# A change to a kernel

A Trainium2 kernel in raw Bass. Each change is traced through the code before it is run; then its result is given, and at the end why.

## The inputs

From the reference program:

~~~python
kernel_name = 'mk_conv_attn_hybrid_d2_conv_nchw512_r4_2ff3ba'
~~~

The reference program's inputs, by name, type and shape:

~~~text
x: float32 [16, 128, 32, 32]
L0_conv_width: float32 []
L0_conv_damp: float32 []
L1_attn_W_q: float32 [128, 128]
L1_attn_W_k: float32 [128, 128]
L1_attn_W_v: float32 [128, 128]
L1_attn_W_out: float32 [128, 128]
L1_ffn_gfc1_w: float32 [128, 128]
L1_ffn_gfc1_b: float32 [128]
L1_ffn_gfc2_w: float32 [8, 128]
L1_ffn_gfc2_b: float32 [8]
L1_ffn_W1: float32 [512, 128]
L1_ffn_b1: float32 [512]
L1_ffn_W2: float32 [128, 512]
L1_ffn_b2: float32 [128]
L1_ffn_ln_g: float32 [128]
L1_ffn_ln_b: float32 [128]
L1_ffn_tv_W1: float32 [8, 512, 128]
L1_ffn_tv_b1: float32 [8, 512]
L1_ffn_tv_W2: float32 [8, 128, 512]
L1_ffn_tv_b2: float32 [8, 128]
L1_ffn_tv_ln_g: float32 [8, 128]
L1_ffn_tv_ln_b: float32 [8, 128]
~~~

## The kernel

This version passes the check below. Parts that the changes do not touch are left out, as marked.

~~~python
from contextlib import ExitStack
import numpy as np
import concourse.bass as bass
from concourse import mybir
F32 = mybir.dt.float32
F16 = mybir.dt.float16
BF16 = mybir.dt.bfloat16
ALU = mybir.AluOpType
ACT = mybir.ActivationFunctionType
AX = mybir.AxisListType
B, C, T = 16, 128, 1024
P = 128
TILES = T // P
NT = B * TILES
HALF = 4
NHALF = NT // HALF
NH, DH = 8, 16
VW = DH + 1
NP = NH // 2
F, E = 512, 8
FC = F // P
# ... lines 22 to 26 left out
NG = B // GB
FI = P // E
FO = F // FI
DO = C // FI
BW = F * C // P
# ... lines 32 to 48 stand in the diff
                    ("hidden_2", 0), ("hidden_hi_2", 0), ("finish", 3)]
FFN_VECTOR_ORDER = [("copy_z", 0), ("stats", 2), ("hidden_lo_0", 1), ("hidden_lo_2", 1), ("add_up", 3),
                    ("mean_var", 2), ("add_eps", 2), ("hidden_hi_1", 0), ("copy_w2", 0), ("shift", 2),
                    ("hidden_hi_3", 0), ("hidden_lo_1", 0), ("hidden_lo_3", 0)]
FFN_GPSIMD_ORDER = [("rsqrt", 2), ("gain", 2)]
def before(stage, other):
    names = [name for name, _ in TENSOR_ORDER]
    skew = dict(TENSOR_ORDER)
    return skew[other] - skew[stage] + (0 if names.index(other) < names.index(stage) else 1)
_COLS = [("cas", P), ("ident", P), ("maskneg", P), ("blk", 2 * VW), ("delta", FI), ("delta2", FI),
         ("onehot", B), ("pos", 1), ("fmask", 1), ("nodc", 1), ("lncoef", P), ("mhalf", HALF)]
# ... lines 60 to 92 left out
def build(nc, d):
    top = ExitStack()
    with top:
        def sb(ctx, name, shape, dt=F32):
            return ctx.enter_context(nc.sbuf_tensor(name, shape, dt))
        def sem(name):
            return top.enter_context(nc.semaphore(name))
        kc = sb(top, "consts", [P, NCONST])
        identb = sb(top, "ident_bf16", [P, P], BF16)
        identh = sb(top, "ident_f16", [P, P], F16)
# ... lines 103 to 130 left out
        s_const = sem("const_loaded")
        s_scal = sem("scalars_loaded")
        s_wts = sem("square_weights_loaded")
        s_small = sem("small_weights_loaded")
        NSMALL = 16 * (1 + 8 + 2 + E)
        s_inv = sem("inverse_ready")
        s_wtr = sem("weights_turned")
        s_wtc = sem("turned_weights_copied")
        x_loaded = [sem(f"x_loaded_{i}") for i in range(2)]
        ones_set = sem("ones_set")
        t1_stored = [sem(f"t1_stored_{i}") for i in range(TILES // 2)]
        ln_done, g2_ready = sem("merged_ln_done"), sem("gate2_ready")
        s_base = sem("base_weights_loaded")
        s_bhi = sem("base_hi_ready")
        s_blo = sem("base_lo_ready")
        base_stored = sem("base_parts_stored")
        base_placed = sem("base_rows_placed")
        s_dch = sem("setup_vector_chain")
        s_ach = sem("setup_scalar_chain")
        s_pch = sem("setup_tensor_chain")
        s_gch = sem("setup_gpsimd_chain")
        early = ExitStack()
        with ExitStack() as su:
            xf = sb(early, "x_f32", [P, 2, HALF * P])
            pk = sb(early, "qk_parts", [P, 4, 2, NH, 4 * DH], F16)
            vp = sb(early, "v_parts", [P, 8, NH, 2 * DH + 1], F16)
            sone = sb(early, "state_ones", [P, NP, 2 * VW])
            yt = sb(early, "t1", [P, TILES, C])
# ... lines 159 to 162 left out
            bwh = sb(early, "base_ffn_hi", [P, 2, BW], F16)
            bwl = sb(early, "base_ffn_lo", [P, 2, BW], F16)
# ... lines 165 to 172 left out
            pa = su.enter_context(nc.psum_tensor("setup_psum", [P, 8, 512], F32))
            SQ = ["L1_attn_W_q", "L1_attn_W_k", "L1_attn_W_v", "L1_attn_W_out", "L1_ffn_gfc1_w"]
            with nc.Block() as block:
                @block.sync
                def _(sp):
                    sp.dma_start(kc[:, :], d["consts"]).then_inc(s_const, 16)
                    sp.dma_start(wid[:, :], d["L0_conv_width"].partition_broadcast(P)).then_inc(s_scal, 16)
                    sp.dma_start(dmp[:, :], d["L0_conv_damp"].partition_broadcast(P)).then_inc(s_scal, 16)
                    for i, name in enumerate(SQ):
                        sp.dma_start(wsq[:, i, :], d[name]).then_inc(s_wts, 16)
# ... lines 183 to 185 left out
                    for i, name in enumerate(("W1", "W2")):
                        flat = d["L1_ffn_" + name].rearrange("a b -> (a b)").rearrange("(p w) -> p w", p=P)
                        sp.dma_start(bw[:, i, :], flat).then_inc(s_base, 16)
# ... lines 189 to 241 left out
                def _(pool):
# ... lines 243 to 245 left out
                    for pair in range(TILES // 2):
                        nc.gpsimd.memset(yt[:, 2 * pair, 0:1], 0.0).then_inc(t1_stored[pair], 16)
                    nc.gpsimd.memset(sone[:, :, :], 1.0)
                    nc.gpsimd.memset(pk[:, :, :, :, :], 0.0)
                    nc.gpsimd.memset(vp[:, :, :, DH:DH + 1], VS).then_inc(ones_set, 1)
                @block.scalar
                def _(act):
# ... lines 253 to 255 left out
                    nc.scalar.activation(bwh[:, :, :], bw[:, :, :], ACT.Copy, scale=WS).then_inc(s_bhi, 1)
                @block.tensor
                def _(pe):
# ... lines 259 to 262 left out
                    for i in range(5):
                        last = nc.tensor.transpose(pa[:, 2 + i // 4, (i % 4) * 128:(i % 4) * 128 + 128], wsq[:, i, :],
                                                   ident)
                    last.then_inc(s_wtr, 1)
# ... lines 267 to 273 left out
        with early, ExitStack() as pa_:
            xh = sb(pa_, "x_hi", [P, 2, HALF * P], F16)
            xl = sb(pa_, "x_lo", [P, 2, HALF * P], F16)
            eq = sb(pa_, "exp_qk", [P, 4, 2 * C])
            rq = sb(pa_, "relu_qk", [P, 4, 2 * C])
            qk = sb(pa_, "qk_f32", [P, 4, 2 * C])
            qkT = sb(pa_, "qkT_parts", [P, 4, 2, NP, P], F16)
            ah = sb(pa_, "scores_hi", [P, 2, NH * P], F16)
            al = sb(pa_, "scores_lo", [P, 2, NH * P], F16)
            sm = sb(pa_, "state_f32", [P, 2, NP, 2 * VW])
            sp2 = sb(pa_, "state_parts", [P, 4, 2, NP, 2 * VW], F16)
            o_ = sb(pa_, "attn_out", [P, 2, C])
            oT = sb(pa_, "attn_outT", [P, 2, C])
            z_ = sb(pa_, "z", [P, 2, C])
            st = sb(pa_, "stats1", [P, 4, 16])
            st2 = sb(pa_, "stats2", [P, 4, 16])
            dn = sb(pa_, "denominators", [P, 2, 2, NH])
            gjunk = sb(pa_, "gate_hidden", [P, P])
# ... lines 292 to 298 stand in the diff
            p_m2 = pa_.enter_context(nc.psum_tensor("p_m2", [P, 512], F32))
# ... lines 300 to 315 stand in the diff
                    eng.wait_ge(s, value)
            def batch(stages, b, old=True, new=True):
                for slot in range(TILES):
                    for k, stage_ in stages:
                        t = slot - k
                        if t >= 0 and new:
                            stage_(b, t)
                        elif t < 0 and old:
                            stage_(b - 1, t + TILES)
            def run(eng, order, stages):
                stages = [(skew, stages[name]) for name, skew in order]
                batch(stages, 0, old=False)
                with eng.Fori(1, B) as b:
                    batch(stages, b)
                batch(stages, B, new=False)
            def cap(n):
                return min(n, NT) if isinstance(n, int) else n
# ... lines 333 to 361 stand in the diff
                        sp.dma_start(dst[0:E, :], d["L1_ffn_" + tvn]).then_inc(s_small, 16)
                        sp.dma_start(dst[E:E + 1, :], d["L1_ffn_" + base].unsqueeze(0)).then_inc(s_small, 16)
                    sp.dma_start(gf1b[:, :], d["L1_ffn_gfc1_b"].unsqueeze(1)).then_inc(s_small, 16)
                    sp.dma_start(gf2b[:, :], d["L1_ffn_gfc2_b"].unsqueeze(1)).then_inc(s_small, 16)
# ... lines 366 to 387 stand in the diff
                def _(pe):
                    mm = nc.tensor.matmul
                    banks = [{"conv": (bn1,), "out_project": (t1_ready,), "gate": (gate_ready,)},
                             {"turn_out": (oT_ready,), "turn_z": (zhi_ready, zlo_ready)}]
                    def bank_read(stage, n):
                        uses = [u for u in banks if stage in u][0]
                        order = [name for name, _ in TENSOR_ORDER if name in uses]
                        previous = order[order.index(stage) - 1]
                        assert TILES - dict(TENSOR_ORDER)[stage] - before(stage, previous) + 1 > 0
                        if isinstance(n, int):
# ... lines 398 to 403 left out
                    def conv(b, t):
                        n = TILES * b + t
                        hf, j = t // HALF, t % HALF
                        if j % 2 == 0:
                            pe.wait_ge(xh_ready, TILES // 2 * b + t // 2 + 1)
                            pe.wait_ge(xl_ready, TILES // 2 * b + t // 2 + 1)
# ... lines 410 to 414 left out
                    def project(b, t):
                        n = TILES * b + t
                        hf, j = t // HALF, t % HALF
                        if j % 2 == 0:
                            pe.wait_ge(xh_ready, TILES // 2 * b + t // 2 + 1)
                            pe.wait_ge(xl_ready, TILES // 2 * b + t // 2 + 1)
                        at_least(pe, exp_ready, n)
                        at_least(pe, relu_ready, n)
                        at_least(pe, vlo_ready, n)
# ... lines 424 to 426 left out
                        mm(p_in[:, :], xl[:, hf, cols], wh[:, C:4 * C], start=False, stop=True).then_inc(in_done, 1)
                    def state(b, t):
                        if t == TILES - 1:
# ... lines 430 to 436 stand in the diff
                            pe.wait_ge(ones_set, 1)
                        at_least(pe, sm_ready, (TILES - 1) * b + t)
                        for a in range(NP):
                            kk = pk[:, t % 4, 1, 2 * a:2 * a + 2, :].rearrange("p h c -> p (h c)")
                            mm(sbank[:, a, :], kk, vp[:, t, 2 * a:2 * a + 2, 0:VW],
                               start=(t == 0 and a == 0), stop=False, skip_group_check=True)
                            last = mm(sbank[:, a, :].rearrange("p (h w) -> p h w", w=VW)[:, :, 0:DH], kk,
# ... lines 444 to 464 stand in the diff
                            mm(bank, identb[:, :], maskb[:, :].unsqueeze(1).broadcast_to([P, NP, P]),
                               start=True, stop=False, skip_group_check=True)
                            for a in range(NP):
                                last = mm(bank[:, a * P:(a + 1) * P],
                                          qkT[r:r + 64, t % 4, 1, a, :], qkT[r:r + 64, t % 4, 0, a, :],
                                          start=False, stop=True, skip_group_check=True)
                            last.then_inc(sc_done[eo], 1)
                        return stage_
                    def values(b, t):
# ... lines 474 to 478 left out
                        if t:
                            pe.wait_ge(sp_ready, (TILES - 1) * b + t)
                        for h in range(NH):
# ... lines 482 to 487 left out
                            last = mm(num[:, h, :], lo, vp[:, t, h, 0:VW], start=False, stop=True,
                                      skip_group_check=True)
                        if t:
                            for a in range(NP):
                                for part in range(2):
                                    last = mm(p_o[:, 2 * VW * a:2 * VW * (a + 1)], qkT[:, t % 4, 0, a, :],
                                              sp2[:, (t - 1) % 4, part, a, :], start=False, stop=True,
                                              skip_group_check=True)
                        last.then_inc(av_done, 1)
                    def turn_out(b, t):
# ... lines 498 to 511 left out
                    def turn_z(b, t):
                        n = TILES * b + t
                        pe.wait_ge(z_ready, n + 1)
                        bank_read("turn_z", n)
                        nc.tensor.transpose(p_m2[:, P:2 * P], z_[:, t % 2, :], ident).then_inc(zt_done, 1)
                    def gate(b, t):
                        n = TILES * b + t
                        pe.wait_ge(zhi_ready, n + 1)
                        pe.wait_ge(zlo_ready, n + 1)
                        bank_read("gate", n)
                        g = p_m1[:, P:2 * P]
                        hi, lo = zh[:, bass.ds(n * P, P)], zl[:, bass.ds(n * P, P)]
                        mm(g, gfh[:, :], hi, start=True, stop=False)
# ... lines 525 to 531 stand in the diff
                    pe.wait_ge(exp_ready, NT)
                    pe.wait_ge(relu_ready, NT)
                    pe.wait_ge(vlo_ready, NT)
                    pe.wait_ge(s_small, NSMALL)
# ... lines 536 to 540 left out
                def _(act):
                    def split_x(b, t):
# ... lines 543 to 550 left out
                        nc.scalar.activation(xh[:, hf, cols], xf[:, hf, cols], ACT.Copy).then_inc(xh_ready, 1)
                    def tv_hi(b, t):
                        if t:
                            return
                        act.wait_ge(ones_set, 1)
# ... lines 556 to 558 left out
                    def read_t1(b, t):
# ... lines 560 to 564 left out
                        nc.scalar.activation(yt[:, t, :], p_m1[:, 0:P], ACT.Copy, scale=1.0 / WSI).then_inc(t1_ready, 1)
                    def v_hi(b, t):
# ... lines 567 to 570 left out
                        nc.scalar.activation(vp[:, t, :, 0:DH],
                                             p_in[:, 2 * C:3 * C].rearrange("p (h i) -> p h i", i=DH),
                                             ACT.Copy, scale=st[:, t % 4, 8:9]).then_inc(vhi_ready, 1)
                    def exp_qk(b, t):
# ... lines 575 to 580 left out
                    def relu_qk(b, t):
# ... lines 582 to 584 left out
                        at_least(act, qk_ready, n - 3)
                        nc.scalar.activation(rq[:, t % 4, :], p_in[:, 0:2 * C], ACT.Relu, scale=st[:, t % 4, 8:9])\
                            .then_inc(relu_ready, 1)
                    def copy_out(b, t):
                        n = TILES * b + t
# ... lines 590 to 602 stand in the diff
                            at_least(act, av_done, n - 1)
                            act.wait_ge(sc_done[eo], n + 1)
                            cols = slice(eo * 512, (eo + 1) * 512)
                            nc.scalar.activation(ah[:, t % 2, cols], p_a[:, cols], ACT.Relu).then_inc(ahi_ready[eo], 1)
                        return stage_
                    def z_hi(b, t):
                        n = TILES * b + t
                        act.wait_ge(ones_set, 1)
                        act.wait_ge(zt_done, n + 1)
                        nc.scalar.activation(zh[:, bass.ds(n * P, P)], p_m2[:, P:2 * P], ACT.Copy).then_inc(zhi_ready, 1)
                    def gate_relu(b, t):
                        n = TILES * b + t
                        if isinstance(n, int) and n == 0:
                            act.wait_ge(s_small, NSMALL)
                        act.wait_ge(ones_set, 1)
                        act.wait_ge(gt_done, n + 1)
# ... lines 619 to 625 stand in the diff
                def _(dve):
                    def stats1(b, t):
                        n = TILES * b + t
                        dve.wait_ge(conv_done, n + 1)
                        nc.vector.bn_stats(st[:, t % 4, 0:6], p_m1[:, 2 * P:3 * P]).then_inc(bn1, 1)
                    def mean_var1(b, t):
                        n = TILES * b + t
                        dve.wait_ge(ones_set, 1)
                        dve.wait_ge(bn1, n + 1)
                        nc.vector.bn_aggr(st[:, t % 4, 6:8], st[:, t % 4, 0:6]).then_inc(mv1, 1)
                    def tv_lo(b, t):
# ... lines 637 to 640 left out
                        nc.vector.scalar_tensor_tensor(tv[1][:, :, cols], tvs[:, :, :], WS, tv[0][:, :, cols],
                                                       ALU.mult, ALU.subtract).then_inc(tv_split, 1)
# ... lines 643 to 647 left out
                    def eps2(b, t):
                        n = TILES * b + t
                        dve.wait_ge(mv2, n + 1)
                        nc.vector.tensor_scalar(st2[:, t % 4, 9:10], st2[:, t % 4, 7:8], EPS, None, ALU.add)\
                            .then_inc(ve2, 1)
                    def v_lo(b, t):
# ... lines 654 to 657 left out
                        nc.vector.scalar_tensor_tensor(
                            vp[:, t, :, VW:VW + DH], p_in[:, 2 * C:3 * C].rearrange("p (h i) -> p h i", i=DH),
                            st[:, t % 4, 8:9], vp[:, t, :, 0:DH], ALU.mult, ALU.subtract).then_inc(vlo_ready, 1)
                    def make_qk(b, t):
                        n = TILES * b + t
                        dve.wait_ge(exp_ready, n + 1)
                        dve.wait_ge(relu_ready, n + 1)
# ... lines 665 to 680 stand in the diff
                        m = (TILES - 1) * b + t
                        dve.wait_ge(su_done, m + 1)
                        at_least(dve, sp_ready, m if t == 0 else m - 1)
                        nc.vector.tensor_tensor(sm[:, t % 2, :, :], sbank,
                                                kcol("blk").unsqueeze(1).broadcast_to([P, NP, 2 * VW]), ALU.mult)\
                            .then_inc(sm_ready, 1)
                    def scores_lo(eo):
                        def stage_(b, t):
                            n = TILES * b + t
                            at_least(dve, av_done, n - 1)
                            dve.wait_ge(ahi_ready[eo], n + 1)
                            cols = slice(eo * 512, (eo + 1) * 512)
                            nc.vector.scalar_tensor_tensor(al[:, t % 2, cols], p_a[:, cols], 0.0, ah[:, t % 2, cols],
                                                           ALU.max, ALU.subtract).then_inc(alo_ready[eo], 1)
                        return stage_
                    def denominator(b, t):
                        n = TILES * b + t
                        dve.wait_ge(av_done, n + 1)
# ... lines 699 to 711 left out
                    def stats2(b, t):
                        n = TILES * b + t
                        dve.wait_ge(t1_ready, n + 1)
                        nc.vector.bn_stats(st2[:, t % 4, 0:6], yt[:, t, :]).then_inc(bn2, 1)
                    def mean_var2(b, t):
                        n = TILES * b + t
                        dve.wait_ge(ones_set, 1)
                        dve.wait_ge(bn2, n + 1)
                        nc.vector.bn_aggr(st2[:, t % 4, 6:8], st2[:, t % 4, 0:6]).then_inc(mv2, 1)
                    def z_lo(b, t):
                        n = TILES * b + t
                        dve.wait_ge(zhi_ready, n + 1)
                        cols = bass.ds(n * P, P)
                        nc.vector.tensor_tensor(zl[:, cols], p_m2[:, P:2 * P], zh[:, cols], ALU.subtract)\
                            .then_inc(zlo_ready, 1)
                    dve.wait_ge(s_bhi, 1)
# ... lines 728 to 734 stand in the diff
                        "z_lo": z_lo})
                    dve.wait_ge(ln_done, 1)
                    nc.vector.tensor_copy(gf2T[:, :], p_in[:, 0:E]).then_inc(g2_ready, 1)
                    nc.vector.tensor_copy(lng[:, :], p_in[:, C:2 * C])
                    nc.vector.tensor_copy(lnb[:, :], p_in[:, 2 * C:2 * C + 1])
                    dve.wait_ge(g2_ready, 1)
                    nc.vector.tensor_copy(gf2rep[:, :, :], gf2T[:, :].unsqueeze(2).broadcast_to([P, E, FI]))
                @block.gpsimd
                def _(pool):
                    mhalf = kc[:, COL["mhalf"][0]:COL["mhalf"][0] + 1]
                    def rsqrt1(b, t):
                        n = TILES * b + t
                        s = st[:, t % 4, :]
                        pool.wait_ge(ve1, n + 1)
                        nc.gpsimd.tensor_tensor(s[:, 8:9], s[:, 9:10], mhalf, ALU.pow).then_inc(rstd1, 1)
                    def rsqrt2(b, t):
                        n = TILES * b + t
# ... lines 752 to 760 stand in the diff
                            last = nc.gpsimd.tensor_tensor(lo, src, pk[:, t % 4, w, :, 0:DH], ALU.subtract)
                        last.then_inc(lo_ready, 1)
                    def state_hi(b, t):
                        if t == TILES - 1:
                            return
                        m = (TILES - 1) * b + t
                        pool.wait_ge(sm_ready, m + 1)
                        at_least(pool, av_done, TILES * b + t - 2)
                        nc.gpsimd.tensor_tensor(sp2[:, t % 4, 0, :, :], sm[:, t % 2, :, :], sone[:, :, :], ALU.mult)\
                            .then_inc(sh_ready, 1)
                    def state_lo(b, t):
                        if t == TILES - 1:
                            return
                        pool.wait_ge(sh_ready, (TILES - 1) * b + t + 1)
                        nc.gpsimd.tensor_tensor(sp2[:, t % 4, 1, :, :], sm[:, t % 2, :, :], sp2[:, t % 4, 0, :, :],
                                                ALU.subtract).then_inc(sp_ready, 1)
                    def split_x(b, t):
                        if t % 2:
                            return
                        hf, j = t // HALF, t % HALF
                        cols = slice(j * P, (j + 2) * P)
# ... lines 782 to 805 stand in the diff
            gsum = sb(pb, "gate_hidden_batch_sums", [P, B])
            gbf = sb(pb, "gate_blocks_f32", [P, B, FI])
            gbh = sb(pb, "gate_blocks_hi", [P, B, FI], F16)
            gbl = sb(pb, "gate_blocks_lo", [P, B, FI], F16)
            b1m = sb(pb, "merged_b1", [P, FC, B])
            b1s = sb(pb, "merged_b1_of_batch", [P, 2, FC])
            b2s = sb(pb, "merged_b2_rows", [64, C], F16)
            b2f = sb(pb, "merged_b2_f32", [B, C])
            wm1 = [sb(pb, f"merged_W1_{s}", [P, GB * F], F16) for s in ("hi", "lo")]
            wm2 = [sb(pb, f"merged_W2_{s}", [P, FC, GB * C], F16) for s in ("hi", "lo")]
# ... lines 816 to 827 left out
            ps = pb.enter_context(nc.psum_tensor("psb", [P, 8, 512], F32))
            (b1_ready, gs_ready, g_done, g9r, b12_done, b_chain, gb_ready, mg_done, mhi_ready, mlo_ready,
             z_copied, w2_copied, f2_done, fbn, fmv, fve, frs, fsh, n_ready, gain_ready, v_ready,
             t_done, ob_ready) = [sem(s) for s in (
# ... lines 832 to 834 left out
            up_done, h_ready, hhi_ready, hlo_ready = [[sem(f"{s}_{c}") for c in range(FC)] for s in
                                                      ("up_done", "h_ready", "hhi_ready", "hlo_ready")]
            b2_cleared = sem("b2_rows_cleared")
            t1_loaded = [sem(f"t1_loaded_{i}") for i in range(2)]
            out_stored = [sem(f"out_stored_{i}") for i in range(2)]
            NB_ = 16
            NQ = 2 * GB
            def at_least(eng, s, value):
                if not isinstance(value, int) or value > 0:
                    eng.wait_ge(s, value)
            HB = 4
            MERGE_PARTS = [range(0, 7), range(7, 12), range(12, NB_)]
            def run(eng, g, order, stages, merge_next=None):
                stages = [(skew, stages[name]) for name, skew in order]
                for slot in range(HB):
                    for k, stage_ in stages:
                        if slot >= k:
                            stage_(g, 0, slot - k)
                with eng.Fori(1, NQ // HB) as pair:
                    for slot in range(HB):
                        for k, stage_ in stages:
                            stage_(g, pair + (slot - k) // HB, (slot - k) % HB)
                for slot in range(NQ, NQ + HB - 1):
                    for k, stage_ in stages:
                        if slot - k < NQ:
                            stage_(g, (slot - k) // HB, (slot - k) % HB)
                    if merge_next and g + 1 < NG:
                        merge_next(g + 1, MERGE_PARTS[slot - NQ])
            def merged_views(kind, i, part):
                src = ps[:, i % 4, :].rearrange("p (j m) -> p m j", j=4)
                if kind == 0:
                    dst = wm1[part][:, :].rearrange("p (m o) -> p m o", o=FO)[:, :, 4 * i:4 * i + 4]
                else:
                    dst = wm2[part][:, i // 2, :].rearrange("p (m o) -> p m o", o=DO)
                    dst = dst[:, :, 4 * (i % 2):4 * (i % 2) + 4]
                return src, dst
            with nc.Block() as block:
                @block.sync
                def _(sp):
                    def load(g, bl, hf):
                        q = NQ * g + 2 * bl + hf
                        if not (isinstance(bl, int) and bl == 0):
                            sp.wait_ge(v_ready, q - 1)
                        sp.dma_start(t1b[:, hf, :, :].rearrange("p a c -> p (a c)"), d["t1"][bass.ds(q * P, P), :])\
                            .then_inc(t1_loaded[hf], 16)
                    def store(g, bl, hf):
                        b = GB * g + bl
                        sp.wait_ge(ob_ready, 2 * b + hf + 1)
                        sp.dma_start(d["out"][bass.ds(b * P, P), hf * 512:(hf + 1) * 512], ob[:, hf, :])\
                            .then_inc(out_stored[hf], 16)
                    for g in range(NG):
                        if g:
                            sp.wait_ge(v_ready, NQ * g)
# ... lines 888 to 895 left out
                    sp.wait_ge(out_stored[0], 16 * (B + 1))
                    sp.wait_ge(out_stored[1], 16 * (B + 1))
                @block.tensor
                def _(pe):
# ... lines 900 to 902 left out
                    mm(ps[0:E, 5, 0:B], gf2T[:, :], gsum[:, :], start=True, stop=True).then_inc(g_done, 1)
                    def merge_biases():
# ... lines 905 to 908 left out
                        mm(ps[0:B, 7, 0:C], g9[:, :], t9b2[:, :], start=True, stop=True).then_inc(b12_done, 1)
                    def merge(g, banks_):
                        for k in banks_:
# ... lines 912 to 917 left out
                            for j in range(4):
# ... lines 919 to 930 left out
                                last = mm(o, base[:, c0:c0 + P], delta2h[:, :, :].rearrange("p b i -> p (b i)"),
                                          start=False, stop=True)
                            last.then_inc(mg_done, 1)
# ... lines 934 to 944 left out
                    def down(j):
                        def stage_(g, pair, h):
# ... lines 947 to 956 left out
                            for c in range(FC):
# ... lines 958 to 962 left out
                                last = mm(o, lo, w2b[:, bb, 0, c, :], start=False, stop=(c == FC - 1))
                            if j == HALF - 1:
                                last.then_inc(f2_done, 1)
                        return stage_
                    def turn(g, pair, h):
                        q, hf = NQ * g + HB * pair + h, h % 2
                        pe.wait_ge(v_ready, q + 1)
                        at_least(pe, ob_ready, q)
                        for j in range(HALF):
                            last = nc.tensor.transpose(ps[:, 6 + hf, j * P:(j + 1) * P], rn[:, hf, j, :], ident)
                        last.then_inc(t_done, 1)
# ... lines 974 to 984 left out
                def _(act):
                    def merged_hi(g, banks_):
                        for k in banks_:
# ... lines 988 to 993 left out
                            src, dst = merged_views(kind, i, 0)
                            nc.scalar.activation(dst, src, ACT.Copy).then_inc(mhi_ready, 1)
# ... lines 996 to 1015 left out
                    def normalise(g, pair, h):
                        q, hf = NQ * g + HB * pair + h, h % 2
                        act.wait_ge(fsh, q + 1)
                        at_least(act, t_done, q - 1)
                        for j in range(HALF):
                            last = nc.scalar.activation(rn[:, hf, j, :], ps[:, 4 + hf, j * P:(j + 1) * P], ACT.Identity,
                                                        bias=rr[:, hf, 1, j:j + 1], scale=rr[:, hf, 0, j:j + 1])
                        last.then_inc(n_ready, 1)
# ... lines 1024 to 1036 left out
                def _(dve):
# ... lines 1038 to 1052 left out
                    nc.vector.tensor_tensor(gbl[:, :, :], gbf[:, :, :], gbh[:, :, :], ALU.subtract).then_inc(gb_ready, 1)
# ... lines 1054 to 1060 left out
                    def merged_lo(g, banks_):
                        for k in banks_:
                            kind, i = k // 8, k % 8
                            dve.wait_ge(mhi_ready, NB_ * g + k + 1)
                            src, hi = merged_views(kind, i, 0)
                            _, lo = merged_views(kind, i, 1)
                            nc.vector.tensor_tensor(lo, src, hi, ALU.subtract).then_inc(mlo_ready, 1)
                    def copy_z(g, pair, h):
# ... lines 1069 to 1074 left out
                        for part, src in enumerate((zh, zl)):
                            last = nc.vector.tensor_copy(zs[:, hf, part, :], src[:, bass.ds(q * HALF * P, HALF * P)])
                        last.then_inc(z_copied, 1)
                    def copy_w2(g, pair, h):
# ... lines 1079 to 1084 left out
                        for part in range(2):
                            last = nc.vector.tensor_copy(w2b[:, bb, part, :, :], wm2[part][:, :, bass.ds(bl * C, C)])
# ... lines 1087 to 1102 left out
                    def stats(g, pair, h):
                        q, hf = NQ * g + HB * pair + h, h % 2
                        dve.wait_ge(f2_done, q + 1)
                        for j in range(HALF):
                            last = nc.vector.bn_stats(rs[:, hf, j, :], ps[:, 4 + hf, j * P:(j + 1) * P])
                        last.then_inc(fbn, 1)
                    def mean_var(g, pair, h):
# ... lines 1110 to 1112 left out
                        for j in range(HALF):
                            last = nc.vector.bn_aggr(rmv[:, hf, j, :], rs[:, hf, j, :])
# ... lines 1115 to 1162 left out
def kernel(**inputs):
# ... lines 1164 to 1175 left out
    for name, a in arrays.items():
        aps[name[3:]] = nc.dram_tensor(name, a.shape, mybir.dt.from_np(a.dtype), kind="ExternalInput").ap()
    aps["t1"] = nc.dram_tensor("t1_rows", (NHALF * P, HALF * C), F32, kind="Internal").ap()
    aps["base_parts"] = nc.dram_tensor("base_parts", (2, 2, P, BW), F16, kind="Internal").ap()
    aps["out"] = nc.dram_tensor("out_0", (B * C, T), F32, kind="ExternalOutput").ap()
# ... lines 1181 to 1183 left out
~~~

## The check

Each version is built for the chip and then run in the instruction-level simulator with its race detector on. The run must end, and the outputs must be finite and agree with the reference within bounds. A version can fail by a data race, a semaphore race, a deadlock, NaN or inf, wrong values, a read of memory that it has not written, or a refusal by the build. The simulator fills memory that was never written with NaN and refuses most reads of bytes that still belong to an earlier tile. The race detector takes semaphore waits and drains, with what follows from them, as order. Queue order serves between TensorE's matmuls and transposes, except in the row-tile case below; on another engine it does not order a compute instruction's write after an earlier compute instruction's read, whatever the distance. It also counts as data races, when nothing orders them, two engines on one PSUM bank and 32-partition quadrant, reads included; two matmuls from different row tiles of one tiling mode into one bank and quadrant; and two Pool instructions in which different Q7 cores both read or both write the same 16 partitions, the cores being counted from each operand's start partition. A wait on an engine's compute instruction covers its earlier compute instructions. Most reads of SBUF or PSUM bytes last written under another tensor's name are refused, padding included.

## Change 1, to the kernel above

~~~diff
--- before.py
+++ after.py
@@ -32,17 +32,18 @@
 TVW = FO * C // B
 EPS = 1e-5
 BIG = -1.0e30
-TENSOR_ORDER = [("scores_0", 3), ("scores_1", 3), ("turn", 2), ("turn_out", 5), ("conv", 0), ("values", 4),
+TENSOR_ORDER = [("scores_0", 3), ("scores_1", 3), ("turn_out", 5), ("conv", 0), ("values", 4),
                 ("gate", 8), ("turn_z", 7), ("project", 0), ("state", 1), ("out_project", 5)]
 SCALAR_ORDER = [("split_x", 0), ("z_hi", 8), ("exp_qk", 1), ("relu_qk", 1), ("read_t1", 6), ("tv_hi", 0),
-                ("v_hi", 1), ("scores_hi_0", 3), ("scores_hi_1", 3), ("copy_out", 5), ("copy_qk", 2),
+                ("v_hi", 1), ("scores_hi_0", 3), ("scores_hi_1", 3), ("copy_out", 5), ("q_hi", 1),
                 ("gate_relu", 8)]
 VECTOR_ORDER = [("denominator", 5), ("read_state", 2), ("invert", 5), ("z_lo", 8), ("divide", 5),
-                ("make_qk", 1), ("stats2", 6), ("qk_hi", 1), ("stats1", 0), ("mean_var2", 6), ("tv_lo", 0),
+                ("make_qk", 1), ("normalise", 7), ("stats2", 6), ("stats1", 0), ("mean_var2", 6), ("tv_lo", 0),
                 ("v_lo", 1), ("mean_var1", 0), ("eps1", 0), ("eps2", 6), ("scores_lo_0", 3),
                 ("scores_lo_1", 3)]
-GPSIMD_ORDER = [("rsqrt2", 7), ("split_x", 0), ("state_hi", 2), ("normalise", 7), ("state_lo", 2),
-                ("qk_lo", 1), ("rsqrt1", 0), ("centre", 6)]
+GPSIMD_ORDER = [("rsqrt2", 7), ("split_x", 0), ("state_hi", 2), ("state_lo", 2),
+                ("k_hi", 1), ("qk_lo", 1), ("rsqrt1", 0)]
+SYNC_ORDER = [("load_x", 0), ("load_tv", 0), ("store", 7), ("turn", 2)]
 FFN_TENSOR_ORDER = [("up_0", 0), ("up_3", 0), ("up_1", 0), ("down_0", 1), ("down_1", 1), ("down_2", 1),
                     ("down_3", 1), ("up_2", 0), ("turn", 3)]
 FFN_SCALAR_ORDER = [("hidden_3", 0), ("hidden_1", 0), ("hidden_hi_0", 0), ("hidden_0", 0), ("normalise", 2),
@@ -292,7 +293,6 @@
             tvs = sb(pa_, "tv_share", [P, 2, TVW])
             p_in = pa_.enter_context(nc.psum_tensor("p_in", [P, 3 * C], F32))
             p_m1 = pa_.enter_context(nc.psum_tensor("p_m1", [P, 512], F32))
-            p_tr = pa_.enter_context(nc.psum_tensor("p_tr", [P, 2, NP, P], F16))
             p_a = pa_.enter_context(nc.psum_tensor("p_a", [P, NH * P], F32))
             p_o = pa_.enter_context(nc.psum_tensor("p_o", [P, 512], F32))
             p_s = pa_.enter_context(nc.psum_tensor("p_s", [P, 512], F32))
@@ -300,16 +300,17 @@
             num = p_o[:, 0:NH * VW].rearrange("p (h w) -> p h w", w=VW)
             sbank = p_s[:, 0:NP * 2 * VW].rearrange("p (a w) -> p a w", w=2 * VW)
             (xh_ready, xl_ready, conv_done, in_done, bn1, mv1, ve1, rstd1, vhi_ready, exp_ready, relu_ready, vlo_ready,
-             qk_ready, hi_ready, lo_ready, tr_done, qkT_ready, su_done, sm_ready, sh_ready, sp_ready,
+             qk_ready, qhi_ready, khi_ready, lo_ready, su_done, sm_ready, sh_ready, sp_ready,
              av_done, den1, den2, o_ready, ot_done, oT_ready, wo_done,
-             t1_ready, bn2, mv2, ve2, rstd2, zc_ready, z_ready, zt_done, zhi_ready, zlo_ready, gt_done, gate_ready) = [
+             t1_ready, bn2, mv2, ve2, rstd2, z_ready, zt_done, zhi_ready, zlo_ready, gt_done, gate_ready) = [
                 sem(s) for s in (
                     "xh_ready xl_ready conv_done in_done bn1 mv1 ve1 rstd1 vhi_ready exp_ready relu_ready vlo_ready "
-                    "qk_ready hi_ready lo_ready tr_done qkT_ready su_done sm_ready sh_ready sp_ready "
+                    "qk_ready qhi_ready khi_ready lo_ready su_done sm_ready sh_ready sp_ready "
                     "av_done den1 den2 o_ready ot_done oT_ready wo_done "
-                    "t1_ready bn2 mv2 ve2 rstd2 zc_ready z_ready zt_done zhi_ready zlo_ready gt_done gate_ready").split()]
+                    "t1_ready bn2 mv2 ve2 rstd2 z_ready zt_done zhi_ready zlo_ready gt_done gate_ready").split()]
             sc_done, ahi_ready, alo_ready = [[sem(f"{name}_{eo}") for eo in range(2)] for name in
                                              ("sc_done", "ahi_ready", "alo_ready")]
+            qk_turned = [sem(f"qk_turned_{i}") for i in range(4)]
             tv_loaded, tv_hi_ready, tv_split = sem("tv_loaded"), sem("tv_hi_ready"), sem("tv_split")
             def at_least(eng, s, value):
                 if not isinstance(value, int) or value > 0:
@@ -333,29 +334,42 @@
             with nc.Block() as block:
                 @block.sync
                 def _(sp):
-                    def load(b, hf):
-                        q = 2 * b + hf
-                        at_least(sp, xh_ready, 2 * (q - 1))
-                        at_least(sp, xl_ready, 2 * (q - 1))
-                        sp.dma_start(xf[:, hf, :], d["x"][bass.ds(b * P, P), hf * HALF * P:(hf + 1) * HALF * P])\
+                    def load_x(b, t):
+                        if t % HALF:
+                            return
+                        hf = t // HALF
+                        sp.wait_ge(ones_set, 1)
+                        sp.wait_ge(xl_ready, TILES // 2 * b + 2 * (hf + 1))
+                        sp.dma_start(xf[:, hf, :], d["x"][bass.ds((b + 1) * P, P), hf * HALF * P:(hf + 1) * HALF * P])\
                             .then_inc(x_loaded[hf], 16)
-                    def load_tv(b):
-                        if not isinstance(b, int):
-                            sp.wait_ge(tv_split, b)
+                    def turn(b, t):
+                        n = TILES * b + t
+                        sp.wait_ge(ones_set, 1)
+                        sp.wait_ge(lo_ready, n + 1)
+                        sp.dma_start_transpose(qkT[:, t % 4, :, :, :].rearrange("p w a c -> p (w a) c"),
+                                               pk[:, t % 4, :, :, :].rearrange("p w h c -> p (w h c)"))\
+                            .then_inc(qk_turned[t % 4], 16)
+                    def load_tv(b, t):
+                        if t != 1:
+                            return
+                        sp.wait_ge(ones_set, 1)
+                        sp.wait_ge(tv_split, b + 1)
+                        tv_rows(b + 1)
+                    def tv_rows(b):
                         for i, src in enumerate((d["L1_ffn_tv_W1"].rearrange("e (i o) d -> (e i) (o d)", i=FI),
                                                  d["L1_ffn_tv_W2"].rearrange("e (i o) f -> (e i) (o f)", i=FI))):
                             sp.dma_start(tvs[:, i, :], src[:, bass.ds(b * TVW, TVW)]).then_inc(tv_loaded, 16)
-                    def store(b, pair):
+                    def store(b, t):
+                        if t % 2 == 0:
+                            return
+                        pair = t // 2
                         hf, i = pair // 2, pair % 2
+                        sp.wait_ge(ones_set, 1)
                         sp.wait_ge(t1_ready, TILES * b + 2 * (pair + 1))
                         sp.dma_start(d["t1"][bass.ds((2 * b + hf) * P, P), 2 * C * i:2 * C * (i + 1)],
                                      yt[:, 2 * pair:2 * pair + 2, :].rearrange("p a c -> p (a c)"))\
                             .then_inc(t1_stored[pair], 16)
-                    load_tv(0)
-                    for part, (done, src) in enumerate(((s_bhi, bwh), (s_blo, bwl))):
-                        sp.wait_ge(done, 1)
-                        sp.dma_start(d["base_parts"][part].rearrange("i p w -> p i w"), src[:, :, :])\
-                            .then_inc(base_stored, 16)
+                    tv_rows(0)
                     sp.dma_start(g2n[:, :], d["L1_ffn_gfc2_w"]).then_inc(s_small, 16)
                     for dst, tvn, base in ((l9g, "tv_ln_g", "ln_g"), (l9b, "tv_ln_b", "ln_b"),
                                            (t9b1, "tv_b1", "b1"), (t9b2, "tv_b2", "b2")):
@@ -366,22 +380,25 @@
                     for e in range(E):
                         sp.dma_start(gf2brep[e * FI:(e + 1) * FI, :],
                                      d["L1_ffn_gfc2_b"][e:e + 1].partition_broadcast(FI)).then_inc(s_small, 16)
+                    stages = [(skew, {"load_x": load_x, "load_tv": load_tv, "store": store, "turn": turn}[name])
+                              for name, skew in SYNC_ORDER]
+                    no_loads = [(skew, {"store": store, "turn": turn}[name])
+                                for name, skew in SYNC_ORDER if not name.startswith("load")]
+                    batch(stages, 0, old=False)
+                    for part, (done, src) in enumerate(((s_bhi, bwh), (s_blo, bwl))):
+                        sp.wait_ge(done, 1)
+                        sp.dma_start(d["base_parts"][part].rearrange("i p w -> p i w"), src[:, :, :])\
+                            .then_inc(base_stored, 16)
                     sp.wait_ge(base_stored, 32)
                     for i, rows in enumerate((w1s, w2s)):
                         for part in range(2):
                             sp.dma_start(rows[part * FI:(part + 1) * FI, :],
                                          d["base_parts"][part, i].rearrange("(a r) w -> a (r w)", a=FI))\
                                 .then_inc(base_placed, 16)
-                    with sp.Fori(1, B) as b:
-                        load(b, 0)
-                        load_tv(b)
-                        store(b - 1, 0)
-                        store(b - 1, 1)
-                        load(b, 1)
-                        store(b - 1, 2)
-                        store(b - 1, 3)
-                    for pair in range(TILES // 2):
-                        store(B - 1, pair)
+                    with sp.Fori(1, B - 1) as b:
+                        batch(stages, b)
+                    batch(no_loads, B - 1)
+                    batch(no_loads, B, new=False)
                     for pair in range(TILES // 2):
                         sp.wait_ge(t1_stored[pair], 16 * (B + 1))
                 @block.tensor
@@ -430,7 +447,7 @@
                             return
                         n = TILES * b + t
                         pe.wait_ge(lo_ready, n + 1)
-                        pe.wait_ge(hi_ready, n + 1)
+                        pe.wait_ge(khi_ready, n + 1)
                         pe.wait_ge(vlo_ready, n + 1)
                         pe.wait_ge(vhi_ready, n + 1)
                         if n == 0 if isinstance(n, int) else False:
@@ -444,21 +461,10 @@
                                       vp[:, t, 2 * a:2 * a + 2, VW:VW + DH],
                                       start=False, stop=True, skip_group_check=True)
                         last.then_inc(su_done, 1)
-                    def turn(b, t):
-                        n = TILES * b + t
-                        pe.wait_ge(lo_ready, n + 1)
-                        pe.wait_ge(hi_ready, n + 1)
-                        at_least(pe, qkT_ready, n)
-                        for w in range(2):
-                            for a in range(NP):
-                                last = nc.tensor.transpose(
-                                    p_tr[:, w, a, :], pk[:, t % 4, w, 2 * a:2 * a + 2, :].rearrange("p h c -> p (h c)"),
-                                    identh[:, :])
-                        last.then_inc(tr_done, 1)
                     def scores(eo):
                         def stage_(b, t):
                             n = TILES * b + t
-                            pe.wait_ge(qkT_ready, n + 1)
+                            pe.wait_ge(qk_turned[t % 4], 32 * b + 16 * (t // 4 + 1))
                             at_least(pe, ahi_ready[eo], n)
                             at_least(pe, alo_ready[eo], n)
                             bank, r = p_a[:, eo * 512:(eo + 1) * 512], 64 * eo
@@ -525,7 +531,7 @@
                         mm(g, gfl[:, :], hi, start=False, stop=False)
                         mm(g, gfh[:, :], lo, start=False, stop=True).then_inc(gt_done, 1)
                     pe.wait_ge(ones_set, 1)
-                    run(pe, TENSOR_ORDER, {"conv": conv, "project": project, "state": state, "turn": turn,
+                    run(pe, TENSOR_ORDER, {"conv": conv, "project": project, "state": state,
                         "scores_0": scores(0), "scores_1": scores(1),
                         "values": values, "turn_out": turn_out, "out_project": out_project, "turn_z": turn_z,
                         "gate": gate})
@@ -590,13 +596,14 @@
                         act.wait_ge(ot_done, n + 1)
                         at_least(act, wo_done, n - 1)
                         nc.scalar.activation(oT[:, t % 2, :], p_m2[:, 0:P], ACT.Copy).then_inc(oT_ready, 1)
-                    def copy_qk(b, t):
-                        n = TILES * b + t
-                        act.wait_ge(tr_done, n + 1)
+                    def q_hi(b, t):
+                        n = TILES * b + t
+                        act.wait_ge(qk_ready, n + 1)
                         at_least(act, av_done, n - 3)
-                        nc.scalar.activation(qkT[:, t % 4, :, :, :].rearrange("p w a c -> p (w a c)"),
-                                             p_tr[:, :, :, :].rearrange("p w a c -> p (w a c)"), ACT.Copy)\
-                            .then_inc(qkT_ready, 1)
+                        src = qk[:, t % 4, 0:C].rearrange("p (h i) -> p h i", i=DH)
+                        dst = pk[:, t % 4, 0, :, :].rearrange("p h (a b i) -> p h a b i", a=2, b=2)[:, :, :, 0, :]
+                        nc.scalar.activation(dst, src.unsqueeze(2).broadcast_to([P, NH, 2, DH]), ACT.Copy)\
+                            .then_inc(qhi_ready, 1)
                     def scores_hi(eo):
                         def stage_(b, t):
                             n = TILES * b + t
@@ -619,7 +626,7 @@
                         nc.scalar.activation(gjunk[:, :], p_m1[:, P:2 * P], ACT.Relu, bias=gf1b[:, 0:1], scale=1.0 / WS,
                                              accum_out=ghs[:, bass.ds(n, 1)]).then_inc(gate_ready, 1)
                     run(act, SCALAR_ORDER, {"tv_hi": tv_hi, "split_x": split_x, "read_t1": read_t1, "v_hi": v_hi,
-                        "exp_qk": exp_qk, "relu_qk": relu_qk, "copy_qk": copy_qk,
+                        "exp_qk": exp_qk, "relu_qk": relu_qk, "q_hi": q_hi,
                         "scores_hi_0": scores_hi(0), "scores_hi_1": scores_hi(1),
                         "copy_out": copy_out, "z_hi": z_hi, "gate_relu": gate_relu})
                 @block.vector
@@ -665,16 +672,13 @@
                         at_least(dve, lo_ready, n - 3)
                         nc.vector.scalar_tensor_tensor(qk[:, t % 4, :], eq[:, t % 4, :], 1.0, rq[:, t % 4, :],
                                                        ALU.min, ALU.add).then_inc(qk_ready, 1)
-                    def qk_hi(b, t):
-                        n = TILES * b + t
-                        dve.wait_ge(qk_ready, n + 1)
-                        at_least(dve, tr_done, n - 3)
-                        for w in range(2):
-                            src = qk[:, t % 4, w * C:(w + 1) * C].rearrange("p (h i) -> p h i", i=DH)
-                            dst = pk[:, t % 4, w, :, :].rearrange("p h (a b i) -> p h a b i", a=2, b=2)
-                            dst = dst[:, :, :, 0, :] if w == 0 else dst[:, :, 0, :, :]
-                            last = nc.vector.tensor_copy(dst, src.unsqueeze(2).broadcast_to([P, NH, 2, DH]))
-                        last.then_inc(hi_ready, 1)
+                    def normalise(b, t):
+                        n = TILES * b + t
+                        dve.wait_ge(mv2, n + 1)
+                        dve.wait_ge(rstd2, n + 1)
+                        at_least(dve, zt_done, n - 1)
+                        nc.vector.tensor_scalar(z_[:, t % 2, :], yt[:, t, :], st2[:, t % 4, 6:7], st2[:, t % 4, 8:9],
+                                                ALU.subtract, ALU.mult).then_inc(z_ready, 1)
                     def read_state(b, t):
                         if t == TILES - 1:
                             return
@@ -728,7 +732,7 @@
                     nc.vector.scalar_tensor_tensor(bwl[:, :, :], bw[:, :, :], WS, bwh[:, :, :], ALU.mult, ALU.subtract)\
                         .then_inc(s_blo, 1)
                     run(dve, VECTOR_ORDER, {"tv_lo": tv_lo, "stats1": stats1, "mean_var1": mean_var1, "v_lo": v_lo,
-                        "make_qk": make_qk, "qk_hi": qk_hi, "read_state": read_state,
+                        "make_qk": make_qk, "normalise": normalise, "read_state": read_state,
                         "scores_lo_0": scores_lo(0), "scores_lo_1": scores_lo(1), "denominator": denominator,
                         "invert": invert, "divide": divide,
                         "stats2": stats2, "mean_var2": mean_var2, "eps1": eps1, "eps2": eps2,
@@ -752,9 +756,18 @@
                         s = st2[:, t % 4, :]
                         pool.wait_ge(ve2, n + 1)
                         nc.gpsimd.tensor_tensor(s[:, 8:9], s[:, 9:10], mhalf, ALU.pow).then_inc(rstd2, 1)
+                    def k_hi(b, t):
+                        n = TILES * b + t
+                        pool.wait_ge(ones_set, 1)
+                        pool.wait_ge(qk_ready, n + 1)
+                        at_least(pool, av_done, n - 3)
+                        src = qk[:, t % 4, C:2 * C].rearrange("p (h i) -> p h i", i=DH)
+                        dst = pk[:, t % 4, 1, :, 0:2 * DH].rearrange("p h (b i) -> p h b i", b=2)
+                        nc.gpsimd.tensor_copy(dst, src.unsqueeze(2).broadcast_to([P, NH, 2, DH])).then_inc(khi_ready, 1)
                     def qk_lo(b, t):
                         n = TILES * b + t
-                        pool.wait_ge(hi_ready, n + 1)
+                        pool.wait_ge(qhi_ready, n + 1)
+                        pool.wait_ge(khi_ready, n + 1)
                         for w in range(2):
                             src = qk[:, t % 4, w * C:(w + 1) * C].rearrange("p (h i) -> p h i", i=DH)
                             lo = pk[:, t % 4, w, :, (1 + w) * DH:(2 + w) * DH]
@@ -782,24 +795,9 @@
                         pool.wait_ge(xh_ready, TILES // 2 * b + t // 2 + 1)
                         nc.gpsimd.tensor_tensor(xl[:, hf, cols], xf[:, hf, cols], xh[:, hf, cols], ALU.subtract)\
                             .then_inc(xl_ready, 1)
-                    def centre(b, t):
-                        n = TILES * b + t
-                        pool.wait_ge(mv2, n + 1)
-                        at_least(pool, zt_done, n)
-                        nc.gpsimd.tensor_tensor(z_[:, t % 2, :], yt[:, t, :],
-                                                st2[:, t % 4, 6:7].broadcast_to([P, C]), ALU.subtract)\
-                            .then_inc(zc_ready, 1)
-                    def normalise(b, t):
-                        n = TILES * b + t
-                        pool.wait_ge(zc_ready, n + 1)
-                        pool.wait_ge(rstd2, n + 1)
-                        nc.gpsimd.tensor_tensor(z_[:, t % 2, :], z_[:, t % 2, :],
-                                                st2[:, t % 4, 8:9].broadcast_to([P, C]), ALU.mult)\
-                            .then_inc(z_ready, 1)
                     run(pool, GPSIMD_ORDER, {"rsqrt1": rsqrt1, "qk_lo": qk_lo,
                         "state_hi": state_hi, "state_lo": state_lo, "split_x": split_x,
-                        "rsqrt2": rsqrt2,
-                        "centre": centre, "normalise": normalise})
+                        "rsqrt2": rsqrt2, "k_hi": k_hi})
         with ExitStack() as pb:
             grep = sb(pb, "gate_by_row", [P, B])
             g9 = sb(pb, "gate_and_one", [E + 1, B])
~~~

### Trace

1. Hunks in order.
- Orders: "turn" leaves TENSOR_ORDER. `copy_qk` becomes `q_hi` at skew 1 on ScalarE, `normalise` moves to VectorE, `centre` goes, and `k_hi` joins Pool. SYNC_ORDER is new: load_x 0, load_tv 0, store 7, turn 2.
- PSUM tensor `p_tr` goes.
- Semaphores: `hi_ready`, `tr_done`, `qkT_ready` and `zc_ready` go; `qhi_ready`, `khi_ready` and `qk_turned[4]` come.
- Sync block: loads, stores and a DMA transpose of `pk` into `qkT` become staged slots; the base_parts store moves after batch 0.
- TensorE: `state` waits `khi_ready`; `scores` waits `qk_turned[t % 4]`.
- ScalarE: `q_hi` writes pk part 0.
- VectorE: `qk_hi` goes, and `normalise` writes `z_` in one instruction.
- Pool: `k_hi` writes pk part 1; `qk_lo` waits for both halves.

2. Removed waits. The printed waits on `hi_ready`, `tr_done`, `qkT_ready` and `zc_ready` are all replaced in the diff: `state` takes `khi_ready`, `scores` takes `qk_turned`, `qk_lo` takes `qhi_ready` and `khi_ready`. Left-out lines may hold others (`values` has some); nothing is guessed about them.

3. Transpose operands. `pk[:, t % 4]` is 2*8*64 = 1024 fp16 columns on 128 partitions, and the destination is `(w a) c` = 8 blocks of 128. The Trainium skill wants a 2-byte dtype, a partition count that is a multiple of 16, an SBUF destination and an HWDGE issuer; F16, 128, `qkT` and the sync queue satisfy it. Every transpose is issued from SP, so there is a single transposing stream and the two-stream corruption does not apply. Legal on the printed lines.

4. Is `pk` complete before the transpose reads it? `sp.wait_ge(lo_ready, n + 1)` follows `qk_lo`, which waits `qhi_ready` and `khi_ready` at n+1. The columns that nothing else fills come from `memset(pk...)`, covered by `ones_set`, since that increment sits on a later Pool instruction. Closed.

5. Are `pk` and `qkT` slots reused too soon? For tile n, `q_hi` and `k_hi` need av_done at n-3, so `values` of tile n-4 has finished. Those values follow the scores of n-4, which waited for that slot's turn, so its read of pk has ended. On TensorE, state(n-4) and the scores matmuls reading qkT precede that `values`, and its own reads of qkT end before its av_done. The new turn(n) comes after `lo_ready`, hence after the same av_done. Closed by the waits on av_done at n - 3 in `q_hi` and `k_hi`.

6. Counts of `qk_turned`. Slot i receives tiles i and i+4 of each batch, 16 each. The scores wait is 32b + 16(t//4 + 1): t=2, b=0 gives 16; t=6 gives 32; b=1, t=2 gives 48. Two turns of one slot are ordered through av_done, so the counts do not mix.

7. `normalise` on VectorE: yt, a mean pointer and an rstd pointer, both F32. It waits mv2 and rstd2 at n+1, and zt_done at n-1 frees the two-deep `z_`. `k_hi` is a Pool copy SBUF to SBUF, [P, 8, 2, 16] on both sides; `q_hi` is the same shape on ScalarE. All operands are in SBUF. Nothing illegal.

8. Value of the `load_x` wait. It loads batch b+1, half hf, after `xl_ready >= 4b + 2(hf+1)`. `split_x` on Pool increments once per even t, so it gives 1, 2, 3, 4 after t = 0, 2, 4, 6. The value protects the buffer. But does the sync queue stand still on it while other engines need the turns queued behind?

9. First trip, sync batch 0. Slot 0: load_x(0,0) waits xl_ready >= 2, from Pool's split_x(0,2) at Pool slot 2. At that point scores (skew 3) have not begun, so Pool and ScalarE reach slot 2 without any turn. It passes. Slot 1 does load_tv(0,1) on tv_split; the body of `tv_lo` is partly left out. Slot 2: turn(0,0). Slot 3: turn(0,1).

10. Sync slot 4. The order inside a slot is load_x, load_tv, store, turn. load_x(0,4) has t % 4 = 0, hf = 1, and stands at `sp.wait_ge(xl_ready, ...)` with value 4. Only after it does turn(0,2) (slot 4, skew 2) get issued. The fourth xl_ready increment is Pool's split_x(0,6), in Pool slot 6.

11. Can Pool reach slot 6? Pool slot 5 holds `qk_lo` at skew 1, tile 4: `pool.wait_ge(qhi_ready, n + 1)` with value 5. The fifth `qhi_ready` comes from q_hi(0,4) in ScalarE slot 5. In SCALAR_ORDER, `scores_hi_0` and `scores_hi_1` (skew 3) precede `q_hi` in the same slot, so ScalarE slot 5 first runs scores_hi(0,2), with `act.wait_ge(sc_done[eo], n + 1)`, value 3.

12. sc_done = 3 needs TensorE's scores(0,2) in slot 5, which waits `qk_turned[2] >= 16`. The only increment that can deliver it is turn(0,2), step 10's instruction behind load_x(0,4). The cycle is: load_x(0,4) on xl_ready 4, split_x(0,6) behind qk_lo(0,4), qhi_ready 5 behind scores_hi(0,2), sc_done 3 from scores(0,2), qk_turned[2] from turn(0,2), behind load_x(0,4).

13. Can a hidden line break it? The wait stands on the one sync queue, and every link is a printed wait or a printed order list run slot by slot by `batch`. ScalarE's own split_x, partly left out, is not needed for the cycle. Batch 0 is unrolled Python, so the order is fixed.

14. Remaining places. `tv_rows(0)` still runs before the stages. `store` first comes in slot 8, that is in the following batch, and is never reached. The base_parts stores now follow batch 0 and are not reached either. Up to sync slot 4, the accesses of tiles 0 and 1 were closed in steps 4 to 7.

15. Weighing: no illegal operand or unordered access showed up before the stall. The cycle of step 12 lies in the first batch and does not depend on timing. The forecast is a deadlock with the sync queue held at load_x(0,4).

Verdict before the run: it deadlocks (chance of passing: 4 in 100).

### Result

The version deadlocked.

~~~text
DeadlockException: Deadlock detected!
simulate(): machine quiescent with 7 timeline(s) still parked — deadlock:
  Core 0: SP waits for PL, PL waits for ACT, ACT waits for PE, PE waits for SP.
  The program has branches, so an instruction said to be still to come may never run.
  Core 0: SP is stuck at I-216 (DMACopy, kernel.py:343): xl_ready (Sem126) is 3 and must be >= 4. PL I-3770 (TensorTensor, kernel.py:796) would add 1, but comes 4 instructions after I-3764, where PL is stuck; 4 more instructions would add to it.
  Core 0: PL is stuck at I-3764 (EventSemaphore, just before kernel.py:774): qhi_ready (Sem138) is 4 and must be >= 5. ACT I-2253 (Activation, kernel.py:605) would add 1, but comes 5 instructions after I-2245, where ACT is stuck; 11 more instructions would add to it.
  Core 0: ACT is stuck at I-2245 (Activation, kernel.py:613): sc_done_0 (Sem163) is 2 and must be >= 3. PE I-599 (Matmult, kernel.py:474) would add 1, but comes 5 instructions after I-594, where PE is stuck; 13 more instructions would add to it.
  Core 0: PE is stuck at I-594 (EventSemaphore, just before kernel.py:471): qk_turned_2 (Sem171) is 0 and must be >= 16. SP I-219 (DmaTransposeAnt, kernel.py:349) would add 16, but comes 2 instructions after I-216, where SP is stuck; 5 more instructions would add to it.
  Core 0: DVE is stuck at I-2950 (BNStats, kernel.py:637): conv_done (Sem127) is 5 and must be >= 6. PE I-613 (Matmult, kernel.py:431) would add 1, but comes 15 instructions after I-594, where PE is stuck; 10 more instructions would add to it.
~~~

## Trying a fix

Step 12 found this fault: SP holds at load_x(0,4) with `xl_ready` 3 of 4, and `qk_turned_2` stays 0 because turn(0,2) is queued behind it. `SYNC_ORDER` sets it off; a repair must issue each slot's turn before its load.

~~~diff
--- before.py
+++ after.py
@@ -44,5 +44,5 @@
 GPSIMD_ORDER = [("rsqrt2", 7), ("split_x", 0), ("state_hi", 2), ("state_lo", 2),
                 ("k_hi", 1), ("qk_lo", 1), ("rsqrt1", 0)]
-SYNC_ORDER = [("load_x", 0), ("load_tv", 0), ("store", 7), ("turn", 2)]
+SYNC_ORDER = [("turn", 2), ("load_x", 0), ("load_tv", 0), ("store", 7)]
 FFN_TENSOR_ORDER = [("up_0", 0), ("up_3", 0), ("up_1", 0), ("down_0", 1), ("down_1", 1), ("down_2", 1),
                     ("down_3", 1), ("up_2", 0), ("turn", 3)]
~~~

turn(0,2) needs only `lo_ready` 3, from Pool slot 3, so it leaves before load_x(0,4) waits. Scores of tile 2 then run, and Pool reaches split_x(0,6) without turn(0,3). In later batches slot 0 issues turn(b-1,6) before load_x(b,0), which closes the same cycle there. All waits and counts stay. The risk is a second fault in places never reached: the later stores, the loop, or the values from the DMA transpose. A pass is likelier. Chance of passing: 77 in 100.

The patched version passed the check.

The run confirms that putting `turn` first in `SYNC_ORDER` cures the deadlock, in the loop over batches too; the patched version was not run on a chip. It adds no wait and keeps the staged loads. `load_tv` and `store` now queue behind the slot's turn. The forecast's "needs only `lo_ready` 3" is false: `turn` also waits `ones_set`, met by then. Its "must issue each slot's turn before its load" is too strict: with both on the sync queue, turn(0,2) must be issued before the queue stands at load_x(0,4), and likewise in later batches, and this order is one way to get that. No other place needs mending.

## Why change 1 failed

A queue passes a wait only when its semaphore is met, so no wait on it may depend on an instruction queued behind it; the rule comes from the code and the message. Before the change the transposes stood on TensorE's queue and `scores` waited on `qkT_ready`, so no transpose could be held behind a load on the sync queue. A chip would hang too; the Trainium skill's page on hangs names unsatisfiable waits as a cause. Not run on a chip.

The trace in hindsight. The forecast of the trace was right, and steps 10 to 12 decided it: the message prints the same links with the same values. Step 9's `load_tv(0, 1)` rested on the partly left-out `tv_lo`; the result settles it for batch 0, since SP got past slot 1. Steps 10 to 13 leaned on nothing unseen for the cycle. Step 2's "all replaced" is false: the old `turn`'s wait on `qkT_ready` guarded `p_tr` and goes with it, and the wait on `zc_ready` goes with `centre`. It also passes over the old load's wait on `xh_ready`, which is dropped; `xl_ready` covers it, since Pool's `split_x` waits `xh_ready` first. None of this touches the cycle. The transpose and the reuse of `pk` and `qkT` in steps 3 to 6 are supported by the patched version, which keeps those lines and passes.

To carry over. When a DMA in the compute chain is put on a queue that also carries waiting loads, follow each load's wait through the other engines' slot orders and check that it needs no DMA issued later on that same queue.
